# A change to a kernel

A Trainium2 kernel in raw Bass for eight cores. Each change is traced through the code before it is run; then its result is given, and at the end why.

## The inputs

From the reference program:

~~~python
kernel_name = 'mk_prb_d1_jaxref_4096_7b7665'
def setup_inputs(seed: int = 0):
    np.random.seed(seed)
    _w = jnp.asarray
    def _L0_attn_setup():
        import jax, jax.numpy as jnp
        import numpy as np
        K_FACTOR = 0.5
        key = jax.random.key(seed)
        k1, k2, k3, k4 = jax.random.split(key, 4)
        B, S, H, I = (1, 2048, 4096, 11008)
        x = jax.random.normal(k1, (B, S, H), dtype=jnp.float32)
        w_gate = jax.random.normal(k2, (I, H), dtype=jnp.float32) * 0.02
        w_up = jax.random.normal(k3, (I, H), dtype=jnp.float32) * 0.02
        w_down = jax.random.normal(k4, (H, I), dtype=jnp.float32) * 0.02
        return {'x': x, 'w_gate': w_gate, 'w_up': w_up, 'w_down': w_down}
    _L0_attn_in = _L0_attn_setup()
    def _L0_ffn_setup():
        import jax, jax.numpy as jnp
        import numpy as np
        SCALE = 16.0 / 8.0
        key = jax.random.key(seed)
        ks = jax.random.split(key, 6)
        B, S, IN, OUT, E, R = (4, 2048, 4096, 4096, 4, 8)
        x = jax.random.normal(ks[0], (B, S, IN), dtype=jnp.float32)
        W = jax.random.normal(ks[1], (OUT, IN), dtype=jnp.float32) * 0.02
        b = jax.random.normal(ks[2], (OUT,), dtype=jnp.float32) * 0.02
        A = jax.random.normal(ks[3], (E, R, IN), dtype=jnp.float32) * 0.02
        Bm = jax.random.normal(ks[4], (E, OUT, R), dtype=jnp.float32) * 0.02
        Wr = jax.random.normal(ks[5], (E, IN), dtype=jnp.float32) * 0.02
        return {'x': x, 'W': W, 'b': b, 'A': A, 'Bm': Bm, 'Wr': Wr}
    _L0_ffn_in = _L0_ffn_setup()
    _d = {
        "L0_attn_x": _L0_attn_in["x"],
        "L0_attn_w_gate": _L0_attn_in["w_gate"],
        "L0_attn_w_up": _L0_attn_in["w_up"],
        "L0_attn_w_down": _L0_attn_in["w_down"],
        "L0_ffn_W": _L0_ffn_in["W"],
        "L0_ffn_b": _L0_ffn_in["b"],
        "L0_ffn_A": _L0_ffn_in["A"],
        "L0_ffn_Bm": _L0_ffn_in["Bm"],
        "L0_ffn_Wr": _L0_ffn_in["Wr"],
    }
    _x0 = _d["L0_attn_x"]
    _d["L0_attn_x"] = jax.random.normal(jax.random.fold_in(jax.random.key(seed), 1), (2, 4096, 4096), dtype=_x0.dtype)
    del _x0
    return _d
~~~

## The kernel

This version passes the check below. Parts that the changes do not touch are left out, as marked.

~~~python
import numpy as np
import ml_dtypes
import concourse.bass as bass
import concourse.mybir as mybir
from contextlib import ExitStack
from concourse.bass_utils import run_bass_kernel_spmd
F32 = mybir.dt.float32
BF16 = mybir.dt.bfloat16
I16 = mybir.dt.int16
I32 = mybir.dt.int32
AF = mybir.ActivationFunctionType
ALU = mybir.AluOpType
# ... lines 13 to 15 left out
TCORE = 1024
# ... lines 17 to 20 left out
NCP = 43
NU = 2 * NCP
ORDER_GU = (4, 5, 1, 7, 2, 3, 6)
ORDER_OUT = (4, 5, 2, 3, 1, 7, 6)
APOS = {m: i for i, m in enumerate(ORDER_GU)}
S4, S1, B10, B00, B11, B01 = range(6)
GU_SLOT = {4: S4, 5: B11, 1: S1, 7: B10, 2: B00, 3: B11, 6: B01}
QUAD = {B00: (0, 0), B01: (0, 1), B10: (1, 0), B11: (1, 1)}
NOP = 4
NVW = 2 * NOP
NW = 2 * NVW
WK = 8
KBN = (11, 11, 11, 10)
KB0 = (0, 11, 22, 33)
# ... lines 35 to 46 left out
NTA = 4
KEEP = float(II - II // 2)
# ... lines 49 to 61 stand in the diff
    t, g = ITEMS[k]
    if k < 2:
# ... lines 64 to 88 left out
def wo_offset(v, h, n):
    kb, op = divmod(v, NOP)
# ... lines 91 to 93 left out
def build_nc():
    nc = bass.Bass("TRN2", target_bir_lowering=False)
    xd = nc.dram_tensor("x", [TCORE, H], F32, kind="ExternalInput").ap()
    wgu = nc.dram_tensor("wgu", [NU, 2, 2, 128, 2048], BF16, kind="ExternalInput").ap()
    wo = nc.dram_tensor("wo", [WO_SIZE], BF16, kind="ExternalInput").ap()
    lbd = nc.dram_tensor("lb", [128, H], BF16, kind="ExternalInput").ap()
    a36 = nc.dram_tensor("a36", [128, 32 * 36], BF16, kind="ExternalInput").ap()
# ... lines 101 to 113 stand in the diff
        SC = ctx.enter_context(nc.sbuf_tensor("SC", [128, 512], F32))
        PSA = ctx.enter_context(nc.psum_tensor("PSA", [128, 4096], F32))
        XA = BIG[:, 0:57344].rearrange("p (m k t) -> p m k t", m=7, k=16)
# ... lines 117 to 126 left out
        def aout(v, m):
            return BIG[:, D_A[m]:D_A[m] + 512 * KBN[v // NOP]].rearrange("p (k t) -> p k t", t=512)
# ... lines 129 to 131 left out
        OF = OB[:].bitcast(F32)
# ... lines 133 to 137 left out
        CB = [OB[:, 10240 + 4096 * i:14336 + 4096 * i].rearrange("p (j w) -> p j w", j=NJ) for i in range(2)]
        JNKA = OB[:, 18432:19456]
        JNKD = OB[:, 19456:20480]
        PS = [OB[:, 10240 + 3584 * i:13824 + 3584 * i].rearrange("p (m t) -> p m t", m=7) for i in range(2)]
        PR = OB[:, 17408:18432].rearrange("p (q t) -> p q t", q=2)
        MT = OB[:, 18432:20480]
        XNB = [XA[:, APOS[(5, 2)[i // 2]], 8 * (i % 2):8 * (i % 2) + 8, 384:512] for i in range(4)]
# ... lines 145 to 147 left out
        EW = [OF[:, 512 * j:512 * j + 512] for j in range(2)]
# ... lines 149 to 154 left out
        THB = CT[:].bitcast(BF16)[:, 0:TCORE]
# ... lines 156 to 158 left out
        LG = SC[:, 0:288].rearrange("p (j n) -> p j n", n=36)
        QTB = SC[:, 288:416].bitcast(BF16).rearrange("p (j n) -> p j n", n=32)
        GM, GS = SC[:, 416:424], SC[:, 424:432]
        G4 = SC[:, 432:464].rearrange("p (j e) -> p j e", e=4)
        GE = SC[:, 464:496].rearrange("p (j e) -> p j e", e=4)
        TH, SS6 = SC[:, 0:48], SC[:, 48:96]
# ... lines 165 to 171 stand in the diff
        ACC, ACQ, JNK4, EPS = LNS[:, 104:108], LNS[:, 108:112], LNS[:, 112:116], LNS[:, 116:117]
        def bank(i):
            return PSA[:, 512 * (i % 8):512 * (i % 8) + 512]
        def bank16(i):
            return bank(i).bitcast(BF16)
        def gbank(i, k):
            return bank(5 * i + k)
        def wbank(w, grp, j):
            return bank(((0, 1), (2, 3))[(w + grp) % 2][j])
        def obank(v, grp, j):
            return bank(((6, 7, 0, 3), (4, 5, 1, 2))[(v + grp) % 2][j])
# ... lines 183 to 202 stand in the diff
        s_sp = [ctx.enter_context(nc.semaphore(f"s_sp{i}")) for i in range(2)]
        s_sl = [ctx.enter_context(nc.semaphore(f"s_sl{i}")) for i in range(2)]
        s_pst = [ctx.enter_context(nc.semaphore(f"s_pst{i}")) for i in range(2)]
        s_wl = [[ctx.enter_context(nc.semaphore(f"s_wl{b}{i}")) for i in range(6)] for b in range(2)]
        s_ol = [ctx.enter_context(nc.semaphore(f"s_ol{i}")) for i in range(6)]
        s_wys = {q: ctx.enter_context(nc.semaphore(f"s_wys{q}")) for q in QUADRANTS}
        s_al = [ctx.enter_context(nc.semaphore(f"s_al{i}")) for i in range(7)]
        s_lb = [ctx.enter_context(nc.semaphore(f"s_lb{i}")) for i in range(2)]
        s_yl = [ctx.enter_context(nc.semaphore(f"s_yl{i}")) for i in range(3)]
        s_ys = [ctx.enter_context(nc.semaphore(f"s_ys{i}")) for i in range(3)]
        blk = ctx.enter_context(nc.Block())
        def tile_row(t):
            tt, j = t % 2, t // 2
            return 512 * (j // 2) + 256 * tt + 128 * (j % 2)
# ... lines 217 to 227 stand in the diff
                n[i % 2] += 16 * 2 * (GROUPS[ITEMS[i][1]][1] - GROUPS[ITEMS[i][1]][0])
            return n[k % 2]
        @blk.sync
        def _(e):
# ... lines 232 to 243 left out
            def load_unit(i):
                o = i - 2
                if i in (0, 1, NCP, NCP + 1):
                    w = NVW - 1 if i < 2 else NW - 1
                    first = i in (0, NCP)
                    e.wait_ge(s_wp, 14 * w + (2 if first else 12))
                    load_b(i, B10)
                    load_b(i, B00)
                    e.wait_ge(s_wp, 14 * w + (8 if first else 14))
# ... lines 253 to 270 left out
            def load_next_wb(w):
                e.wait_ge(s_wp, 14 * w + 2)
                load_wb(w + 1, B10)
                e.wait_ge(s_wp, 14 * w + 6)
                e.wait_ge(s_ws6, w + 1)
                load_wb(w + 1, B00)
                e.wait_ge(s_wp, 14 * w + 10)
                load_wb(w + 1, B11)
                e.wait_ge(s_wp, 14 * w + 12)
                load_wb(w + 1, B01)
            def load_item(k):
                t, g = ITEMS[k]
                u0, u1 = GROUPS[g]
                if k == 0:
                    e.wait_ge(s_wys["01"], 16 * NOP)
                for i in range(2):
                    e.wait_ge(s_sp[i], 16 * ((u1 + 1 - i) // 2))
                if k >= 2:
                    e.wait_ge(s_dc, k - 1)
                    e.wait_ge(s_ac, k - 1)
# ... lines 291 to 296 left out
            def load_ob(v, s):
                h, n = QUAD[s]
                kb = KBN[v // NOP]
                o = wo_offset(v, h, n)
# ... lines 301 to 310 stand in the diff
                e.dma_start(out=LB[op % 2], in_=lbd[:, 1024 * op:1024 * op + 1024].rearrange("p (n c) -> p n c", n=2)
                            ).then_inc(s_lb[op % 2], 16)
# ... lines 313 to 336 left out
            e.wait_ge(s_pr, 7 * (NCP - 1))
# ... lines 338 to 340 left out
            e.wait_ge(s_pr, 7 * (NCP - 1) + 3)
            load_wb(NVW, B11)
            e.wait_ge(s_pr, 7 * (NCP - 1) + 5)
# ... lines 344 to 350 left out
            for i in range(NCP, NU):
                load_unit(i)
            e.wait_ge(s_pr, 7 * (NU - 1))
            e.wait_ge(s_sb, 2 * (NU - 1))
            load_ob(0, B10)
# ... lines 356 to 366 stand in the diff
            e.wait_ge(s_sb, 2 * NU)
            load_ob(0, B01)
            load_a(0, 7)
            load_a(0, 6)
            for i in range(2):
                e.wait_ge(s_pst[i], 16 * ((NCP + 1 - i) // 2))
            for v in range(NV):
                nxt = v + 1
                kb = v // NOP
# ... lines 376 to 412 left out
        def _(e):
# ... lines 414 to 443 left out
            e.dma_start(out=IDENT[:], in_=idd).then_inc(s_id, 16)
# ... lines 445 to 447 left out
            for q in QUADRANTS:
                e.wait_ge(s_wys[q], 16 * NOP)
            for i in range(NCP):
                e.wait_ge(s_sil, i + 1)
                e.dma_start(out=std[i], in_=SSF[i % 2]).then_inc(s_sp[i % 2], 16)
                if 4 <= i < 12:
# ... lines 454 to 464 stand in the diff
            e.wait_ge(s_wys["01"], 32 * NOP)
            s_load(0)
            s_load(1)
            e.wait_ge(s_wys["00"], 32 * NOP)
# ... lines 469 to 475 stand in the diff
                    add_x(1, c - 4)
            e.wait_ge(s_acc, 256)
            for i in range(2):
                e.wait_ge(s_pst[i], 16 * ((NCP + 1 - i) // 2))
# ... lines 480 to 486 left out
        def _(e):
            def x_transposes(t, q):
# ... lines 489 to 492 left out
                for k in range(8):
                    mm = e.transpose(bank16(4 + n % 3)[:, 128 * k:128 * k + 128], XNB[n % 4][:, k, :], IDENT[:])
                mm.then_inc(s_xtr, 1)
            def logits(t):
# ... lines 497 to 499 left out
                for hc in range(32):
# ... lines 501 to 503 left out
                    mm = e.matmul(bank(7)[:, 36 * jj:36 * jj + 36],
                                  XA[:, APOS[m], kk, 128 * j:128 * j + 128], A36[:, hc, :],
                                  start=(hc == 0), stop=(hc == 31))
                mm.then_inc(s_lgt, 1)
            def q_transposes():
                e.wait_ge(s_qtb, 1)
                for j in range(8):
                    mm = e.transpose(bank16(7)[0:32, 128 * j:128 * j + 128], QTB[:, j, :], IDENT[:])
                mm.then_inc(s_qt, 1)
# ... lines 513 to 516 left out
            def product(i, m, k, start):
                src = gslot(i, GU_SLOT[m])
                for kk in range(16):
                    mm = e.matmul(gbank(i, k), src[:, 128 * kk:128 * kk + 128], XA[:, APOS[m], kk, :],
                                  start=(start and kk == 0), stop=(kk == 15), skip_group_check=not start)
                mm.then_inc(s_pr, 1)
            def unit(i):
                use_bank(i, 0)
                if i == 0:
                    e.wait_ge(s_wd7, NVW)
# ... lines 527 to 532 stand in the diff
                    e.wait_ge(s_xs, 16)
# ... lines 534 to 536 left out
                if i == 0:
                    e.wait_ge(s_wd6, NVW)
                    e.wait_ge(s_xs, 18)
# ... lines 540 to 543 left out
                if i == NCP:
                    e.wait_ge(s_wd6, NW)
                if i == 0:
                    e.wait_ge(s_xs, 20)
# ... lines 548 to 559 left out
            def w_product(w, p):
                b, v = divmod(w, NVW)
                pair, kb = divmod(w, 2)
                m = ORDER_OUT[p]
                grp = p % 2
                what = {4: S4, 5: B11, 2: B00, 3: "S3", 1: B11, 7: B10, 6: B01}[m]
# ... lines 566 to 568 left out
                elif m == 5:
                    e.wait_ge(s_wl[b][W_SLOT[w][B11]], W_LOADED[w][B11])
# ... lines 571 to 577 stand in the diff
                if w == NVW and m == 5:
                    e.wait_ge(s_fy, NCP)
                    e.wait_ge(s_fz, NCP)
                for j in range(2):
                    if m == 4:
                        if w:
                            e.wait_ge(s_wa7 if kb else s_wd7, 2 * (pair + kb - 1) + j + 1)
                    elif m == 5:
                        if w:
                            e.wait_ge(s_wa6 if kb else s_wd6, 2 * (pair + kb - 1) + j + 1)
                    elif m == 2:
                        e.wait_ge(s_wd4 if kb else s_wa4, 2 * pair + j + 1)
                    elif m == 3:
                        e.wait_ge(s_w5, 2 * w + j + 1)
                    elif m == 1:
                        e.wait_ge(s_wd2 if kb else s_wa2, 2 * pair + j + 1)
                    elif m == 7:
                        e.wait_ge(s_wd3 if kb else s_wa3, 2 * pair + j + 1)
                    else:
                        e.wait_ge(s_w1, 2 * w + j + 1)
                    c = 256 * b + 128 * j
                    for k in range(WK):
                        mm = e.matmul(wbank(w, grp, j), XA[:, APOS[m], WK * kb + k, c:c + 128],
# ... lines 601 to 612 stand in the diff
                kb = v // NOP
                n = KBN[kb]
                a, b = aout(v, m), oslot(v, what)
                op = v % NOP
                extra = {2: (QF[:, 512:1024], LB[op % 2][:, 0, :]), 3: (QF[:, 0:512], LB[op % 2][:, 1, :]),
                         1: (QF[:, 0:512], LB[op % 2][:, 0, :]), 6: (QD, LS)}.get(m) if kb == LAST else None
                e.wait_ge(s_al[APOS[m]], 16 * (kb + 1))
                if extra:
                    e.wait_ge(s_ls, op + 1)
                for j in range(NJ):
# ... lines 623 to 638 left out
                    for k in range(n):
                        mm = e.matmul(obank(v, grp, j), a[:, k, 128 * j:128 * j + 128], b[:, 512 * k:512 * k + 512],
                                      start=(start and k == 0),
                                      stop=(k == n - 1 and not extra), skip_group_check=not start)
                    if extra:
                        mm = e.matmul(obank(v, grp, j), extra[0][:, 128 * j:128 * j + 128], extra[1], start=False,
# ... lines 645 to 687 left out
        def _(e):
# ... lines 689 to 703 left out
            def x_out(t, q):
                tt, j = t % 2, t // 2
                e.wait_ge(s_xtr, 4 * t + q + 1)
                m = ((3, 7), (6, 4))[tt][q // 2]
                e.activation(out=XA[:, APOS[m], 8 * (q % 2):8 * (q % 2) + 8, 128 * j:128 * j + 128],
                             in_=bank16(4 + (4 * t + q) % 3).rearrange("p (k t) -> p k t", t=128),
                             func=AF.Copy).then_inc(s_xea, 1)
            def sum_of(t):
                e.wait_ge(s_x[4 + 2 * t], 16)
                e.wait_ge(s_x[5 + 2 * t], 16)
                for q in range(4):
                    e.drain()
                    e.activation(out=JNKX, in_=XB[t][:, 1024 * q:1024 * q + 1024], func=AF.Copy,
                                 accum_out=ACC[:, q:q + 1])
                e.drain()
                e.activation(out=JNK4, in_=ACC, func=AF.Copy, scale=-1.0 / H, accum_out=NMEAN[:, t:t + 1])
# ... lines 720 to 733 left out
            def bisect(it):
                e.wait_ge(s_bm, it + 1)
                for j in range(4, 8):
                    e.drain()
                    mm = e.activation(out=JNKA, in_=CB[1][:, j - 4, :], func=AF.Sign, bias=NTM[:, j:j + 1],
                                      accum_out=C8[:, j:j + 1])
                mm.then_inc(s_ba, 1)
            def count(k, step):
                t, g = ITEMS[k]
                w = gcols(g)
                if step == 0:
                    if k == 0:
                        e.wait_ge(s_th, 1)
                    e.wait_ge(s_ab, k + 1)
                for i in range(NTA * step, NTA * step + NTA):
# ... lines 749 to 751 left out
                    mm = e.activation(out=JNKA[:, 0:w], in_=CB[k % 2][:, j, 0:w], func=AF.Sign,
                                      bias=NEGT[:, c:c + 1], accum_out=CTA[:, c, g:g + 1])
                if step == 3:
                    mm.then_inc(s_ac, 1)
            def gap(n):
                if GAP_BIS <= n < GAP_BIS + NBIS:
                    bisect(n - GAP_BIS)
                for k in range(len(ITEMS)):
                    if 0 <= n - ITEM_GAP[k] < 4:
                        count(k, n - ITEM_GAP[k])
            def y1(i):
                e.wait_ge(s_pr, 7 * i + 1)
# ... lines 764 to 770 stand in the diff
                if i > NCP + 1:
                    e.wait_ge(s_p, i - 1 - NCP)
                if i == NCP:
                    e.wait_ge(s_wys["00"], 32 * NOP)
                e.activation(out=T2[i % 2], in_=gbank(i, 0), func=AF.Copy).then_inc(s_y2, 1)
            def gate_unit(i):
                y1(i)
                if i == 0:
# ... lines 779 to 784 stand in the diff
                if i == 0:
# ... lines 786 to 792 stand in the diff
                e.activation(out=SS[i % 2][:, 1, :], in_=gbank(i, 1), func=AF.Silu).then_inc(s_fz, 1)
                gap(3 * i + 2)
                e.wait_ge(s_f6, i + 1)
                e.activation(out=SS[i % 2][:, 3, :], in_=T2[i % 2], func=AF.Silu).then_inc(s_sil, 1)
# ... lines 797 to 808 left out
                    e.activation(out=D2[j], in_=obank(v, 0, j), func=AF.Copy).then_inc(s_dy2, 1)
# ... lines 810 to 820 stand in the diff
                    normalize(t, 0)
                    normalize(t, 1)
                    x_out(t, 0)
                    normalize(t, 2)
                    x_out(t, 1)
                    normalize(t, 3)
                    x_out(t, 2)
                    x_out(t, 3)
                    return
                if w == NVW:
                    e.wait_ge(s_f6, NCP)
# ... lines 832 to 841 stand in the diff
                for p, q, sem in ((2, "10", s_wa2), (3, "01", s_wa3), (5, "00", s_wa7), (6, "11", s_wa6)):
                    for j in range(2):
                        e.wait_ge(s_wp, 14 * w + 2 * p + j + 1)
# ... lines 845 to 857 stand in the diff
                normalize(t, 1)
                x_out(t, 0)
# ... lines 860 to 866 stand in the diff
            for i in range(NCP):
                gate_unit(i)
            for w in range(NVW, NW):
                w_unit(w)
            for i in range(NCP, NU):
# ... lines 872 to 876 left out
        def _(e):
# ... lines 878 to 884 left out
            def variance(t):
# ... lines 886 to 888 left out
                e.tensor_scalar(out=NMEAN[:, t:t + 1], in0=MV[:, t, 0:1], scalar1=-1.0, scalar2=None, op0=ALU.mult)
                e.tensor_scalar(out=VE[:, t:t + 1], in0=MV[:, t, 1:2], scalar1=1e-5, scalar2=None, op0=ALU.add
# ... lines 891 to 913 stand in the diff
                e.drain()
                e.reduce_max(out=GM, in_=LG[:, :, 0:4], axis=AX.X)
                e.drain()
                e.tensor_tensor(out=G4, in0=LG[:, :, 0:4], in1=GM.unsqueeze(2).broadcast_to([128, 8, 4]),
                                op=ALU.subtract).then_inc(s_gsub, 1)
            def mix():
# ... lines 920 to 928 left out
                for j in range(8):
                    mm = e.tensor_tensor(out=QTB[:, j, :].rearrange("p (e r) -> p e r", r=8),
                                         in0=LG[:, j, 4:36].rearrange("p (e r) -> p e r", r=8),
                                         in1=G4[:, j, :].unsqueeze(2).broadcast_to([128, 4, 8]), op=ALU.mult)
                mm.then_inc(s_qtb, 1)
# ... lines 934 to 936 left out
            def item_magnitude(k):
                t, g = ITEMS[k]
                e.wait_ge(s_ct[k % 2], ct_total(k))
                magnitude(CB[k % 2][:, :, 0:gcols(g)], CB[k % 2][:, :, 0:gcols(g)]).then_inc(s_ab, 1)
# ... lines 941 to 992 left out
            def count(k, step):
# ... lines 994 to 999 left out
                for i in range((NTH - NTA) * step, (NTH - NTA) * step + NTH - NTA):
# ... lines 1001 to 1003 left out
                    mm = e.tensor_scalar(out=JNKD[:, 0:w], in0=CB[k % 2][:, j, 0:w],
# ... lines 1005 to 1008 left out
            def gap(n):
                sample_gap(n)
                for k in range(len(ITEMS)):
                    if 0 <= n - ITEM_GAP[k] < 4:
                        count(k, n - ITEM_GAP[k])
            def threshold():
                e.drain()
                e.reduce_sum(out=SS6[:, NHALF:], in_=CTD, axis=AX.X)
                e.wait_ge(s_ac, len(ITEMS))
                e.reduce_sum(out=SS6[:, 0:NHALF], in_=CTA, axis=AX.X)
                e.drain()
                e.tensor_scalar(out=SS6[:, 0:NHALF], in0=SS6[:, 0:NHALF], scalar1=0.5, scalar2=II / 2 - KEEP,
                                op0=ALU.mult, op1=ALU.add)
                e.tensor_scalar(out=SS6[:, NHALF:], in0=SS6[:, NHALF:], scalar1=KEEP, scalar2=None, op0=ALU.subtract)
                e.drain()
                e.tensor_tensor(out=DD, in0=SS6[:, 0:40], in1=SS6[:, 8:48], op=ALU.subtract)
                e.drain()
                e.tensor_scalar(out=DD, in0=DD, scalar1=1.0, scalar2=None, op0=ALU.max)
                e.drain()
                e.reciprocal(out=DD, in_=DD)
                e.drain()
                e.tensor_tensor(out=FF, in0=SS6[:, 0:40], in1=DD, op=ALU.mult)
                e.drain()
                e.tensor_tensor(out=FF, in0=FF, in1=LO, op=ALU.max)
                e.drain()
                e.tensor_tensor(out=FF, in0=FF, in1=HI, op=ALU.min)
                e.drain()
                e.tensor_tensor(out=FF, in0=FF, in1=WID, op=ALU.mult)
                e.drain()
                e.reduce_sum(out=OFF, in_=FF.rearrange("p (t j) -> p j t", j=8), axis=AX.X)
                e.drain()
                e.tensor_tensor(out=THR, in0=OFF, in1=TH[:, 0:8], op=ALU.add)
# ... lines 1041 to 1048 stand in the diff
                e.drain()
                e.wait_ge(w[B10], n)
                e.wait_ge(w[B00], n)
                e.tensor_tensor(out=gslot(i, S4), in0=gslot(i, B10), in1=gslot(i, B00), op=ALU.subtract
                                ).then_inc(s_sa, 1)
                e.wait_ge(w[B11], n)
                e.tensor_tensor(out=gslot(i, S1), in0=gslot(i, B00), in1=gslot(i, B11), op=ALU.add).then_inc(s_sa, 1)
                e.tensor_tensor(out=gslot(i, B10), in0=gslot(i, B10), in1=gslot(i, B11), op=ALU.add).then_inc(s_sa, 1)
# ... lines 1057 to 1067 left out
            def products(i):
                c = i - NCP
                sl, ps = SS[i % 2], PS[c % 2]
                if c >= 2:
                    e.wait_ge(s_pst[c % 2], 16 * (c // 2))
                e.drain()
                e.tensor_tensor(out=ps[:, APOS[3], :], in0=T3[i % 2], in1=sl[:, 0, :], op=ALU.mult)
                e.tensor_tensor(out=PR[:, 1, :], in0=gbank(i, 0), in1=sl[:, 2, :], op=ALU.mult).then_inc(s_fy, 1)
# ... lines 1076 to 1084 left out
            def unit(i):
                gate = i < NCP
                e.wait_ge(s_pr, 7 * i + 2)
                e.wait_ge(s_y1, i + 1)
                e.tensor_tensor(out=T1[i % 2], in0=T1[i % 2], in1=gbank(i, 1), op=ALU.subtract).then_inc(s_q, 1)
# ... lines 1090 to 1093 left out
                e.wait_ge(s_pr, 7 * i + 3)
# ... lines 1095 to 1098 left out
                if i == NCP - 1:
                    w_s4(NVW)
                elif i + 1 < NU:
                    ahead(i + 1)
                else:
                    out_s4(0)
# ... lines 1105 to 1111 stand in the diff
                    e.wait_ge(s_s0, i - 1)
                e.drain()
                if i == 0:
                    e.wait_ge(s_wys["00"], 16 * NOP)
                elif i == NCP:
                    e.wait_ge(s_wys["11"], 32 * NOP)
# ... lines 1118 to 1122 left out
                e.wait_ge(s_pr, 7 * i + 6)
                e.wait_ge(s_y2, i + 1)
                e.tensor_tensor(out=T2[i % 2], in0=gbank(i, 1), in1=T2[i % 2], op=ALU.subtract).then_inc(s_r, 1)
                e.drain()
                e.tensor_tensor(out=T2[i % 2], in0=T2[i % 2], in1=T1[i % 2], op=ALU.add)
                e.wait_ge(s_pr, 7 * i + 7)
                e.drain()
                e.tensor_tensor(out=T2[i % 2], in0=gbank(i, 4), in1=T2[i % 2], op=ALU.add).then_inc(s_f6, 1)
                if i == 0:
                    e.wait_ge(s_qt, 1)
                    e.tensor_copy(out=QF[0:32, :], in_=bank16(7)[0:32, :]).then_inc(s_qe, 1)
# ... lines 1134 to 1139 left out
            def w_s4(w):
# ... lines 1141 to 1144 left out
                e.tensor_tensor(out=wslot(w, S4), in0=wslot(w, B10), in1=wslot(w, B00), op=ALU.subtract
                                ).then_inc(s_ws4, 1)
            def w_unit(w):
                b, v = divmod(w, NVW)
# ... lines 1149 to 1165 stand in the diff
                        e.wait_ge(s_wp, 14 * w + j + 1)
                        e.tensor_tensor(out=EW[j], in0=wbank(w, 0, j), in1=EW[j], op=ALU.add).then_inc(s_wd4, 1)
                    e.drain()
                else:
                    e.wait_ge(s_wa4, 2 * pair + 2)
                for j in range(2):
                    e.wait_ge(s_wp, 14 * w + 2 + j + 1)
# ... lines 1173 to 1180 stand in the diff
                        e.tensor_tensor(out=yw["10"][:, j, :], in0=wbank(w, 0, j), in1=yw["10"][:, j, :], op=ALU.add
                                        ).then_inc(s_wd2, 1)
                    for j in range(2):
# ... lines 1184 to 1190 stand in the diff
                    ahead(NCP)
                else:
# ... lines 1193 to 1225 stand in the diff
                e.wait_ge(s_ol[slot[B10]], n[B10])
                e.wait_ge(s_ol[slot[B00]], n[B00])
                e.tensor_tensor(out=oslot(v, S4), in0=oslot(v, B10), in1=oslot(v, B00), op=ALU.subtract
                                ).then_inc(s_s4, 1)
            def out_unit(v):
# ... lines 1231 to 1236 left out
                if v == 0:
                    e.wait_ge(s_pr, 7 * NU)
                else:
                    e.wait_ge(s_dp, 28 * v)
                e.wait_ge(s_ol[slot[B11]], n[B11])
# ... lines 1242 to 1289 left out
                    e.tensor_tensor(out=yr(3)[:, j, :], in0=obank(v, 0, j), in1=yr(3)[:, j, :], op=ALU.add
                                    ).then_inc(s_do11, 1)
# ... lines 1292 to 1309 stand in the diff
                unit(i)
            for w in range(NVW, NW):
                w_unit(w)
            for i in range(NCP, NU):
# ... lines 1314 to 1328 left out
    for kb in range(len(KBN)):
# ... lines 1330 to 1344 left out
~~~

## The check

Each version is built for the chip and then run in the instruction-level simulator with its race detector on. The run must end, and the outputs must be finite and agree with the reference within bounds. A version can fail by a data race, a semaphore race, a deadlock, NaN or inf, wrong values, a read of memory that it has not written, or a refusal by the build. The simulator fills memory that was never written with NaN and refuses most reads of bytes that still belong to an earlier tile.

## Change 1, to the kernel above

~~~diff
--- before.py
+++ after.py
@@ -49,13 +49,15 @@
 GAP_SAMPLE = 18
 GAP_BIS = 21
 GAP_COUNT = 30
+W_GAPS_DVE = {0: (129, 130, 131), 2: (132, 133, 134, 135), 4: (136, 137, 138, 139)}
+W_GAPS_ACT = {1: (129, 130, 131), 3: (132, 133, 134, 135), 5: (136, 137, 138, 139)}
 def gcols(g):
     return 256 * (GROUPS[g][1] - GROUPS[g][0])
 def item_gaps():
     out = []
     for k, (t, g) in enumerate(ITEMS):
         ready = 3 * (GROUPS[g][1] + 1)
-        out.append(max(ready, out[-1] + 4) if out else GAP_COUNT)
+        out.append(max(ready, out[-1] + (5 if g < 9 else 4)) if out else GAP_COUNT)
     return out
 ITEM_GAP = item_gaps()
 def item_load_unit(k):
@@ -101,13 +103,13 @@
     idd = nc.dram_tensor("ident", [128, 128], BF16, kind="ExternalInput").ap()
     yd = nc.dram_tensor("y", [TCORE, H], F32, kind="ExternalOutput").ap()
     std = nc.dram_tensor("st", [NCP, 128, 2048], BF16, kind="Internal").ap()
-    pdd = nc.dram_tensor("pd", [NCP, 128, 7 * 512], BF16, kind="Internal").ap()
+    pdd = nc.dram_tensor("pd", [len(KBN), 7, 128, 512 * KBN[0]], BF16, kind="Internal").ap()
     ypd = nc.dram_tensor("yp", [TCORE, H], F32, kind="Internal").ap()
-    thd = nc.dram_tensor("thd", [TCORE], BF16, kind="Internal").ap()
     with ExitStack() as ctx:
         BIG = ctx.enter_context(nc.sbuf_tensor("BIG", [128, 81920], BF16))
         OB = ctx.enter_context(nc.sbuf_tensor("OB", [128, 20480], BF16))
         IDENT = ctx.enter_context(nc.sbuf_tensor("IDENT", [128, 128], BF16))
+        ONES = ctx.enter_context(nc.sbuf_tensor("ONES", [128, 128], BF16))
         CT = ctx.enter_context(nc.sbuf_tensor("CT", [128, 576], F32))
         QF = ctx.enter_context(nc.sbuf_tensor("QF", [128, TCORE], BF16))
         LNS = ctx.enter_context(nc.sbuf_tensor("LNS", [128, 120], F32))
@@ -165,7 +167,6 @@
         DD, FF, WID, LO, HI = (SC[:, 96 + 40 * i:136 + 40 * i] for i in range(5))
         NEGT = SC[:, 296:328]
         MEAN, TMID, NTM, C8, IND, OFF, THR = (SC[:, 328 + 8 * i:336 + 8 * i] for i in range(7))
-        THB8 = SC[:, 384:388].bitcast(BF16)
         BST = LNS[:, 0:48].rearrange("p (a b) -> p a b", b=6)
         MV = LNS[:, 48:64].rearrange("p (j a) -> p j a", a=2)
         VE, LV, RSTD, NMEAN, NMR = (LNS[:, 64 + 8 * i:72 + 8 * i] for i in range(5))
@@ -183,20 +184,20 @@
         names = ("s_id", "s_a36", "s_var", "s_rstd", "s_xn", "s_xtr", "s_xea", "s_xed", "s_lgt", "s_xs", "s_gsub",
                  "s_gexp", "s_qtb", "s_qt", "s_qe", "s_qz",
                  "s_sa", "s_sb", "s_pr", "s_y1", "s_q", "s_y2", "s_fy", "s_fz", "s_fx", "s_f7", "s_f6", "s_s0", "s_r",
-                 "s_sil", "s_ab", "s_bm", "s_ba", "s_th", "s_ac", "s_dc", "s_thr", "s_thd", "s_thb", "s_p",
+                 "s_sil", "s_ab", "s_bm", "s_ba", "s_th", "s_ac", "s_dc", "s_dg", "s_thm", "s_tho", "s_p",
                  "s_ps", "s_s3", "s_s7", "s_s1", "s_s6", "s_s4", "s_ls", "s_dp", "s_dy1", "s_dq", "s_dy2", "s_do10",
                  "s_do01", "s_do00", "s_do11", "s_dt1", "s_dw", "s_eps", "s_acc", "s_wp", "s_wa4", "s_wd4", "s_w5", "s_wa2",
                  "s_wd2", "s_wa3", "s_wd3", "s_w1", "s_wa7", "s_wd7", "s_wa6", "s_wd6", "s_ws4", "s_ws3", "s_ws7",
-                 "s_ws1", "s_ws6")
+                 "s_ws1", "s_ws6", "s_wde")
         S = {n: ctx.enter_context(nc.semaphore(n)) for n in names}
         (s_id, s_a36, s_var, s_rstd, s_xn, s_xtr, s_xea, s_xed, s_lgt, s_xs, s_gsub,
          s_gexp, s_qtb, s_qt, s_qe, s_qz,
          s_sa, s_sb, s_pr, s_y1, s_q, s_y2, s_fy, s_fz, s_fx, s_f7, s_f6, s_s0, s_r,
-         s_sil, s_ab, s_bm, s_ba, s_th, s_ac, s_dc, s_thr, s_thd, s_thb, s_p,
+         s_sil, s_ab, s_bm, s_ba, s_th, s_ac, s_dc, s_dg, s_thm, s_tho, s_p,
          s_ps, s_s3, s_s7, s_s1, s_s6, s_s4, s_ls, s_dp, s_dy1, s_dq, s_dy2, s_do10,
          s_do01, s_do00, s_do11, s_dt1, s_dw, s_eps, s_acc, s_wp, s_wa4, s_wd4, s_w5, s_wa2,
          s_wd2, s_wa3, s_wd3, s_w1, s_wa7, s_wd7, s_wa6, s_wd6, s_ws4, s_ws3, s_ws7,
-         s_ws1, s_ws6) = (S[n] for n in names)
+         s_ws1, s_ws6, s_wde) = (S[n] for n in names)
         s_x = [ctx.enter_context(nc.semaphore(f"s_x{i}")) for i in range(4 + 2 * NTILE)]
         s_w = [[ctx.enter_context(nc.semaphore(f"s_w{i}_{q}")) for q in range(6)] for i in range(2)]
         s_ct = [ctx.enter_context(nc.semaphore(f"s_ct{i}")) for i in range(2)]
@@ -217,11 +218,11 @@
         def evicted(e, n):
             t, q = divmod(n, 4)
             if t >= 4:
-                e.wait_ge(s_xea, 12 + 4 * (t - 4) + q + 1)
-            elif q < 3:
-                e.wait_ge(s_xea, 3 * t + q + 1)
+                e.wait_ge(s_xea, 8 + 4 * (t - 4) + q + 1)
+            elif q < 2:
+                e.wait_ge(s_xea, 2 * t + q + 1)
             else:
-                e.wait_ge(s_xed, t + 1)
+                e.wait_ge(s_xed, 2 * t + q - 1)
         def ct_total(k):
             n = [0, 0]
             for i in range(k + 1):
@@ -301,10 +302,8 @@
                 e.dma_start(out=oslot(v, s), in_=wo[o:o + 128 * 512 * kb].rearrange("(p f) -> p f", p=128)
                             ).then_inc(s_ol[OUT_SLOT[v][s]], 16)
             def load_a(kb, m):
-                c0, n = KB0[kb], KBN[kb]
                 i = APOS[m]
-                e.dma_start(out=aout(NOP * kb, m),
-                            in_=pdd[c0:c0 + n, :, 512 * i:512 * i + 512].rearrange("c p t -> p c t")
+                e.dma_start(out=aout(NOP * kb, m).rearrange("p k t -> p (k t)"), in_=pdd[kb, i, :, 0:512 * KBN[kb]]
                             ).then_inc(s_al[i], 16)
             def load_lora(v):
                 op = v % NOP
@@ -356,11 +355,13 @@
             load_ob(0, B00)
             for i in range(2):
                 e.wait_ge(s_pst[i], 16 * ((KBN[0] + 1 - i) // 2))
-            for m in (4, 5, 2, 3):
+            for m in (4, 5):
                 e.wait_ge(s_pr, 7 * (NU - 1) + D_FREE[m])
                 load_a(0, m)
-                if m == 3:
-                    load_ob(0, B11)
+            e.wait_ge(s_pr, 7 * (NU - 1) + 4)
+            load_ob(0, B11)
+            load_a(0, 2)
+            load_a(0, 3)
             e.wait_ge(s_pr, 7 * (NU - 1) + D_FREE[1])
             load_a(0, 1)
             e.wait_ge(s_pr, 7 * (NU - 1) + 7)
@@ -454,11 +455,6 @@
                     add_x(0, i - 4)
             w_store(NOP)
             w_store(NOP + 1)
-            e.wait_ge(s_thr, 1)
-            with nc.allow_non_contiguous_dma(reason="one threshold a row"):
-                e.dma_start(out=thd.rearrange("(j p) -> p j", p=128), in_=THB8).then_inc(s_thd, 16)
-            e.wait_ge(s_thd, 16)
-            e.dma_start(out=THB, in_=thd.rearrange("(o n) -> o n", o=1).broadcast_to([128, TCORE])).then_inc(s_thb, 16)
             w_store(NOP + 2)
             w_store(NOP + 3)
             e.wait_ge(s_wys["10"], 32 * NOP)
@@ -469,7 +465,9 @@
             e.wait_ge(s_wys["11"], 32 * NOP)
             for c in range(NCP):
                 e.wait_ge(s_ps, c + 1)
-                e.dma_start(out=pdd[c], in_=PS[c % 2].rearrange("p m t -> p (m t)")).then_inc(s_pst[c % 2], 16)
+                kb, k = divmod(c, KBN[0])
+                e.dma_start(out=pdd[kb, :, :, 512 * k:512 * k + 512].rearrange("m p t -> p m t"), in_=PS[c % 2]
+                            ).then_inc(s_pst[c % 2], 16)
                 if c + 2 < NCP:
                     s_load(c + 2)
                 if 4 <= c < 12:
@@ -527,6 +525,8 @@
                 e.wait_ge(s_sa, 3 * i + 1)
                 product(i, 4, 0, True)
                 use_bank(i, 1)
+                if i == NCP + 1:
+                    e.wait_ge(s_tho, 2)
                 if i == NCP:
                     e.wait_ge(s_wd7, NW)
                 if i == 0:
@@ -571,7 +571,7 @@
                 elif m != 2:
                     e.wait_ge({3: s_ws3, 1: s_ws1, 7: s_ws7, 6: s_ws6}[m], w + 1)
                 if w == 0 and m in (5, 2, 1, 7, 6):
-                    e.wait_ge(s_xs, 5 + {5: 1, 2: 2, 1: 3, 7: 4, 6: 5}[m])
+                    e.wait_ge(s_xs, {5: 4, 2: 5, 1: 6, 7: 8, 6: 10}[m])
                 if w == NVW and m == 4:
                     e.wait_ge(s_f7, NCP - 1)
                     e.wait_ge(s_f6, NCP - 1)
@@ -601,12 +601,20 @@
                                       rhs[:, 512 * k:512 * k + 512], start=(k == 0 and m not in (2, 3)),
                                       stop=(k == WK - 1), skip_group_check=m in (2, 3))
                     mm.then_inc(s_wp, 1)
+            def spread_thresholds():
+                e.wait_ge(s_dg, 1)
+                for c in range(8):
+                    mm = e.matmul(bank(5 + c // 4)[:, 128 * (c % 4):128 * (c % 4) + 128], ONES[:],
+                                  JNKD[:, 128 * c:128 * c + 128], start=True, stop=True)
+                mm.then_inc(s_thm, 1)
             def w_unit(w):
                 tile = 4 + w // 2 if w < NVW and w % 2 else None
                 for p in range(7):
                     w_product(w, p)
                     if tile is not None and 2 <= p < 6:
                         x_transposes(tile, p - 2)
+                    if w == NW - 1 and p == 3:
+                        spread_thresholds()
                 if tile is not None:
                     logits(tile)
             def out_product(v, m, what, grp, start):
@@ -764,7 +772,7 @@
                 if i >= 2:
                     e.wait_ge(s_f6, i - 1)
                 if i in (0, NCP):
-                    e.wait_ge(s_wd7, NVW if i == 0 else NW)
+                    e.wait_ge(s_wde, NOP if i == 0 else 2 * NOP)
                 e.activation(out=T1[i % 2], in_=gbank(i, 0), func=AF.Copy).then_inc(s_y1, 1)
             def y2(i):
                 e.wait_ge(s_pr, 7 * i + 5)
@@ -779,6 +787,7 @@
                     e.wait_ge(s_gsub, 1)
                     e.activation(out=GE, in_=G4, func=AF.Exp).then_inc(s_gexp, 1)
                 gap(3 * i)
+                gap(3 * i + 1)
                 if i >= 2:
                     e.wait_ge(s_sp[i % 2], 16 * (i // 2))
                 e.wait_ge(s_f7, i + 1)
@@ -786,7 +795,6 @@
                     e.wait_ge(s_wys["11"], 16 * NOP)
                     e.wait_ge(s_wys["10"], 16 * NOP)
                 e.activation(out=SS[i % 2][:, 0, :], in_=T3[i % 2], func=AF.Silu).then_inc(s_s0, 1)
-                gap(3 * i + 1)
                 y2(i)
                 e.activation(out=SS[i % 2][:, 2, :], in_=gbank(i, 0), func=AF.Silu).then_inc(s_fy, 1)
                 e.wait_ge(s_r, i + 1)
@@ -810,11 +818,10 @@
             def w_unit(w):
                 b, v = divmod(w, NVW)
                 pair, kb = divmod(w, 2)
-                n = 3 * (NCP + v)
                 if kb:
                     if b:
-                        for i in range(3):
-                            gap(n + i)
+                        for n in W_GAPS_ACT.get(v, ()):
+                            gap(n)
                         return
                     t = 4 + v // 2
                     squares_of(t)
@@ -832,10 +839,8 @@
                 for j in range(2):
                     e.wait_ge(s_wp, 14 * w + j + 1)
                     if pair:
-                        e.wait_ge(s_wd7, 2 * pair)
+                        e.wait_ge(s_wde, pair)
                     e.activation(out=EW[j], in_=wbank(w, 0, j), func=AF.Copy).then_inc(s_wa4, 1)
-                if b:
-                    gap(n)
                 if w == NVW:
                     for i in range(2):
                         e.wait_ge(s_sp[i], 16 * ((NCP + 1 - i) // 2))
@@ -845,13 +850,8 @@
                         if pair:
                             e.wait_ge(s_wys[q], 16 * pair)
                         e.activation(out=YW[b][q][:, j, :], in_=wbank(w, p % 2, j), func=AF.Copy).then_inc(sem, 1)
-                    if p == 3:
-                        if b:
-                            gap(n + 1)
-                        else:
-                            sum_of(4 + v // 2)
-                if b:
-                    gap(n + 2)
+                    if p == 3 and not b:
+                        sum_of(4 + v // 2)
             for t in range(4):
                 rstd(t)
                 normalize(t, 0)
@@ -860,7 +860,6 @@
                 normalize(t, 2)
                 x_out(t, 1)
                 normalize(t, 3)
-                x_out(t, 2)
             e.wait_ge(s_eps, 1)
             for w in range(NVW):
                 w_unit(w)
@@ -891,23 +890,26 @@
                                 ).then_inc(s_var, 1)
             def x_out(t):
                 tt, j = t % 2, t // 2
-                e.wait_ge(s_xtr, 4 * t + 4)
                 m = (7, 4)[tt]
-                e.tensor_copy(out=XA[:, APOS[m], 8:16, 128 * j:128 * j + 128],
-                              in_=bank16(4 + (4 * t + 3) % 3).rearrange("p (k t) -> p k t", t=128)).then_inc(s_xed, 1)
-            def x_sums(j):
+                for q in (2, 3):
+                    e.wait_ge(s_xtr, 4 * t + q + 1)
+                    e.tensor_copy(out=XA[:, APOS[m], 8 * (q - 2):8 * (q - 2) + 8, 128 * j:128 * j + 128],
+                                  in_=bank16(4 + (4 * t + q) % 3).rearrange("p (k t) -> p k t", t=128)
+                                  ).then_inc(s_xed, 1)
+            def x_sum(j, m):
                 def of(m):
                     return XA[:, APOS[m], :, 128 * j:128 * j + 128]
+                a, b, op = {5: (3, 7, ALU.add), 2: (6, 4, ALU.add), 1: (3, 4, ALU.add), 7: (7, 4, ALU.subtract),
+                            6: (6, 3, ALU.subtract)}[m]
+                e.tensor_tensor(out=of(m), in0=of(a), in1=of(b), op=op).then_inc(s_xs, 1)
+            def x_sums(j, which=(5, 2, 1, 7, 6)):
                 for q in range(4):
                     evicted(e, 8 * j + q)
                     evicted(e, 8 * j + 4 + q)
                 e.wait_ge(s_lgt, 2 * j + 2)
                 e.drain()
-                e.tensor_tensor(out=of(5), in0=of(3), in1=of(7), op=ALU.add).then_inc(s_xs, 1)
-                e.tensor_tensor(out=of(2), in0=of(6), in1=of(4), op=ALU.add).then_inc(s_xs, 1)
-                e.tensor_tensor(out=of(1), in0=of(3), in1=of(4), op=ALU.add).then_inc(s_xs, 1)
-                e.tensor_tensor(out=of(7), in0=of(7), in1=of(4), op=ALU.subtract).then_inc(s_xs, 1)
-                e.tensor_tensor(out=of(6), in0=of(6), in1=of(3), op=ALU.subtract).then_inc(s_xs, 1)
+                for m in which:
+                    x_sum(j, m)
             def gates():
                 e.wait_ge(s_lgt, 8)
                 e.tensor_copy(out=LG, in_=bank(7)[:, 0:288].rearrange("p (j n) -> p j n", n=36))
@@ -1041,8 +1043,16 @@
                 e.drain()
                 e.tensor_scalar(out=THR.bitcast(I32), in0=THR.bitcast(I32), scalar1=-65536, scalar2=None,
                                 op0=ALU.bitwise_and)
-                e.drain()
-                e.tensor_copy(out=THB8, in_=THR).then_inc(s_thr, 1)
+            def diagonals():
+                e.drain()
+                for c in range(8):
+                    mm = e.tensor_scalar(out=JNKD[:, 128 * c:128 * c + 128], in0=IDENT[:], scalar1=THR[:, c:c + 1],
+                                         scalar2=None, op0=ALU.mult)
+                mm.then_inc(s_dg, 1)
+            def thresholds():
+                e.wait_ge(s_thm, 1)
+                for t in range(2):
+                    e.tensor_copy(out=THB[:, 512 * t:512 * t + 512], in_=bank(5 + t)).then_inc(s_tho, 1)
             def ahead(i):
                 w = s_w[i % 2]
                 n = 16 * (i // 2 + 1)
@@ -1105,7 +1115,8 @@
                 if i == 0:
                     gates()
                 elif i == NCP:
-                    e.wait_ge(s_thb, 16)
+                    thresholds()
+                    e.drain()
                     mask(0)
                 e.wait_ge(s_pr, 7 * i + 4)
                 if gate and i >= 2:
@@ -1149,17 +1160,19 @@
                 pair, kb = divmod(w, 2)
                 slot, n = W_SLOT[w], W_LOADED[w]
                 yw = YW[b]
-                g = 3 * (NCP + v)
+                gaps = W_GAPS_DVE.get(v, ()) if b else ()
                 if w == NVW:
                     e.wait_ge(s_pr, 7 * NCP)
                 elif w:
                     e.wait_ge(s_wp, 14 * w)
-                if b and v == 4:
-                    threshold()
                 e.wait_ge(s_wl[b][slot[B11]], n[B11])
                 e.wait_ge(s_wl[b][slot[B01]], n[B01])
                 e.tensor_tensor(out=wslot(w, "S3"), in0=wslot(w, B01), in1=wslot(w, B11), op=ALU.subtract
                                 ).then_inc(s_ws3, 1)
+                if w == 0:
+                    for m in (7, 6):
+                        x_sum(0, m)
+                        x_sum(1, m)
                 e.tensor_tensor(out=wslot(w, B10), in0=wslot(w, B10), in1=wslot(w, B11), op=ALU.add).then_inc(s_ws7, 1)
                 if kb:
                     for j in range(2):
@@ -1173,8 +1186,10 @@
                     e.tensor_tensor(out=EW[j], in0=EW[j], in1=wbank(w, 1, j), op=ALU.subtract).then_inc(s_w5, 1)
                 e.tensor_tensor(out=wslot(w, B11), in0=wslot(w, B00), in1=wslot(w, B11), op=ALU.add).then_inc(s_ws1, 1)
                 e.tensor_tensor(out=wslot(w, B01), in0=wslot(w, B00), in1=wslot(w, B01), op=ALU.add).then_inc(s_ws6, 1)
-                if b:
-                    gap(g)
+                for n in gaps[:2]:
+                    gap(n)
+                if w == NW - 2:
+                    threshold()
                 if kb:
                     for j in range(2):
                         e.wait_ge(s_wp, 14 * w + 4 + j + 1)
@@ -1184,7 +1199,17 @@
                         e.wait_ge(s_wp, 14 * w + 6 + j + 1)
                         e.tensor_tensor(out=yw["01"][:, j, :], in0=wbank(w, 1, j), in1=yw["01"][:, j, :], op=ALU.add
                                         ).then_inc(s_wd3, 1)
-                e.wait_ge(s_wp, 14 * w + 8)
+                    e.drain()
+                    e.tensor_tensor(out=yw["11"], in0=yw["11"], in1=yw["01"], op=ALU.add)
+                    e.drain()
+                    e.tensor_tensor(out=yw["11"], in0=yw["11"], in1=yw["10"], op=ALU.subtract)
+                for j in range(2):
+                    e.wait_ge(s_wp, 14 * w + 8 + j + 1)
+                    e.tensor_tensor(out=EW[j], in0=wbank(w, 0, j), in1=EW[j], op=ALU.add).then_inc(s_w1, 1)
+                if kb:
+                    e.drain()
+                    for j in range(2):
+                        e.tensor_tensor(out=yw["00"][:, j, :], in0=yw["00"][:, j, :], in1=EW[j], op=ALU.add)
                 if w == NVW - 1:
                     ahead(0)
                 elif w == NW - 1:
@@ -1193,33 +1218,25 @@
                     w_s4(w + 1)
                 if kb:
                     e.drain()
-                    e.tensor_tensor(out=yw["11"], in0=yw["11"], in1=yw["01"], op=ALU.add)
-                    e.drain()
-                    e.tensor_tensor(out=yw["11"], in0=yw["11"], in1=yw["10"], op=ALU.subtract)
-                for j in range(2):
-                    e.wait_ge(s_wp, 14 * w + 8 + j + 1)
-                    e.tensor_tensor(out=EW[j], in0=wbank(w, 0, j), in1=EW[j], op=ALU.add).then_inc(s_w1, 1)
-                if b:
-                    gap(g + 1)
-                if kb:
-                    e.drain()
-                    for j in range(2):
-                        e.tensor_tensor(out=yw["00"][:, j, :], in0=yw["00"][:, j, :], in1=EW[j], op=ALU.add)
-                        e.tensor_tensor(out=yw["11"][:, j, :], in0=yw["11"][:, j, :], in1=EW[j], op=ALU.add)
-                    e.drain()
                     for j in range(2):
                         e.wait_ge(s_wp, 14 * w + 10 + j + 1)
                         e.tensor_tensor(out=yw["00"][:, j, :], in0=wbank(w, 1, j), in1=yw["00"][:, j, :], op=ALU.add
                                         ).then_inc(s_wd7, 1)
                     for j in range(2):
+                        mm = e.tensor_tensor(out=yw["11"][:, j, :], in0=yw["11"][:, j, :], in1=EW[j], op=ALU.add)
+                    mm.then_inc(s_wde, 1)
+                    e.drain()
+                    for j in range(2):
                         e.wait_ge(s_wp, 14 * w + 12 + j + 1)
                         e.tensor_tensor(out=yw["11"][:, j, :], in0=wbank(w, 0, j), in1=yw["11"][:, j, :], op=ALU.add
                                         ).then_inc(s_wd6, 1)
-                if b:
-                    gap(g + 2)
-                elif v == 4:
+                for n in gaps[2:]:
+                    gap(n)
+                if w == NW - 2:
+                    diagonals()
+                if not b and v == 4:
                     x_sums(2)
-                elif v == 7:
+                elif not b and v == 7:
                     x_sums(3)
             def out_s4(v):
                 slot, n = OUT_SLOT[v], OUT_LOADED[v]
@@ -1292,18 +1309,18 @@
             e.memset(QF[:], 0.0).then_inc(s_qz, 1)
             e.wait_ge(s_qz, 1)
             e.memset(QF[32:33, :], 1.0)
+            e.memset(ONES[:], 1.0)
             e.memset(EPS, 1e-5).then_inc(s_eps, 1)
             for t in range(4):
                 stats(t)
                 variance(t)
                 if t:
                     x_out(t - 1)
-                if t == 3:
-                    x_sums(0)
+            x_sums(0, (5, 2, 1))
             x_out(3)
             e.wait_ge(s_xn, 8)
             w_s4(0)
-            x_sums(1)
+            x_sums(1, (5, 2, 1))
             for w in range(NVW):
                 w_unit(w)
             for i in range(NCP):
~~~

### Trace

1. Hunks in order.
 - Constants: `W_GAPS_DVE` and `W_GAPS_ACT` are added, and item spacing becomes 5 for g < 9.
 - DRAM: `pdd` is re-laid as [4, 7, 128, 5632] and `thd` goes. SBUF: `ONES` is added and `THB8` goes.
 - Semaphores: `s_thr`, `s_thd`, `s_thb` become `s_dg`, `s_thm`, `s_tho`; `s_wde` is new. `evicted` is recounted.
 - Sync queue: `load_a` reads the new layout; the first A loads and B11 are reordered.
 - The store queue loses the threshold round trip and writes the new `pdd`.
 - PE: a wait on `s_tho` at unit 44, new `s_xs` numbers, and `spread_thresholds` on banks 5 and 6.
 - ACT: `s_wde` waits, `gap(3*i+1)` earlier, gaps in W units moved, `x_out(t, 2)` dropped for t < 4.
 - DVE: two evictions per early tile, sums split, diagonals and thresholds added, W-unit order changed, `ONES` memset.

2. Evictions. ACT now does q = 0, 1 for tiles 0 to 3, so `s_xea` ends that phase at 8. DVE does q = 2, 3, so `s_xed` rises by 2 a tile.
 - `evicted`: t=0, q=2 waits xed 1; q=3 waits 2; t=3, q=3 waits 8; t=4, q=0 waits xea 9. Each matches its producer.
 - Destination: ACT's formula gives m = (7, 4)[tt] and columns 8*(q%2); DVE uses 8*(q-2), the same.
 - DVE reaches `x_out(0)` after `variance(1)`, which ACT needs for `rstd(1)`, so no cycle appears.

3. Sums. Does PE's number table match the increments?
 - `x_sums(0, (5,2,1))` gives 1 to 3 and `x_sums(1, ...)` gives 4 to 6. `w_unit(0)` then issues 7 for tile pairs 0 and 1 (7, 8) and 6 for both (9, 10).
 - PE waits `{5: 4, 2: 5, 1: 6, 7: 8, 6: 10}`; each is the later column's increment.
 - Sum 7 is in place and sum 5 reads 7 earlier on the same engine. The x_sums wait on `s_lgt` 4 covers the logits' reads.
 - x_sums(2) and (3) bring 11 to 20, so unit 0's waits 16, 18, 20 keep their meaning.

4. Item schedule. `GROUPS` and `ITEMS` are left out. CB has 1024 columns per j, which suggests 11 groups of at most 4 chunks and 22 items.
 - On that reading the starts are 30, 35, ..., 115 for k = 17, then 123, 127, 132, 136. The last step is 139, exactly the last entry of both gap tables. Item 19 covers 127 to 130, split between unit 42 and the W units.
 - DVE tables use v = 0, 2, 4; ACT tables use v = 1, 3, 5, on the `kb` branch that reads them.

5. Could the later ACT counts deadlock with `load_item(21)`, which waits `s_ac` 20? Item 19 finishes on ACT at w=9.
 - ACT's w=9 branch waits on no PE product of w=9. ACT w=8 needs, beside earlier work, only PE w=8, and DVE w=8 now issues its `s_w1` adds before `w_s4(9)`. Even a load placed early on the sync queue does not close a cycle.
 - `threshold()` at w=14 waits all `s_ac`; ACT's w=13 counts precede w=14 there, and the DVE wait `s_wa4` there lies downstream of them. It closes.

6. `gap(3*i+1)` now comes before ACT's `s_f7` wait and `s_s0` increment. Can DVE need `s_s0` of unit i before supplying `s_ab` or `s_bm`? The printed DVE wait is `e.wait_ge(s_s0, i - 1)`, two units back, and `s_y1` is already posted. DVE's gap position is left out, but that gap already had to precede y2.

7. W-unit reordering on DVE.
 - RAW on EW in an even unit: `s_w5` writes EW and the `s_w1` add reads it with no drain. The wait is 14w+9; PE's product 3 waits `s_w5` at 2w+j+1, so 14w+9 implies completion. That is needed, since the Trainium skill's VectorE page says program order alone does not make such a read safe.
 - Odd unit: a drain precedes `yw["11"] += yw["01"]`, another precedes the subtract, another precedes the `yw["00"]` add, and another precedes the `s_wd7` adds. `yw["11"] += EW` is followed by a drain before the `s_wd6` adds.
 - ACT's writes of `yw["11"]` at w-1 precede: PE's m=5 waits `s_wa6`, and DVE has passed 14w+4.
 - Dropping the wait 14w+8 before `w_s4`/`ahead` costs nothing, because 14w+10 now stands first.

8. `s_wde`: one increment per odd unit, 4 then 8. ACT waits `pair` before rewriting EW: at w=2 it needs 1, posted at w=1 after the last EW read. `y1` waits 4 and 8, also past that read. DVE's reads of `yw["10"]` and `yw["01"]` precede the increment as well, so ACT's next overwrite is ordered.

9. Threshold spread. `THR` is masked to bf16 bits, so `IDENT * THR[:, c]` in bf16 is exact. Ones transposed times the diagonal puts THR[n, c] on every partition at column 128*c+n, the old (j p) order.
 - Operands: bf16 SBUF inputs, fp32 PSUM output 128 wide, a fp32 [128, 1] scalar; all legal. Each `start=True` clears bits only, and each group is complete, so four share a bank safely (the skill's PSUM page).
 - `ONES` is memset on DVE long before `s_dg`, with drains between.
 - JNKD lies inside `MT`; `mask(0)` comes after `thresholds()`, which waits `s_thm`, so PE has finished reading. JNKA's ACT writes ended before `s_ac`.

10. Banks 5 and 6. Unit 42 uses 210 % 8 = 2, so banks 2 to 6. PE waited `s_fy`, `s_fz` at 43 in w=8, and bank 6's reader is DVE's f6, before `s_dg`. The reader of k=3 is left out. W units of b=1 use banks 0 to 3 only.
 - Unit 43 uses 7, 0, 1, 2, 3. Unit 44 uses 4, 5, 6, 7, 0, and `e.wait_ge(s_tho, 2)` stands before its product into k=1, bank 5. That excludes a collision with DVE's copies.
 - Cycle check: `s_dg` comes at the end of DVE w=14, needing no PE w=15 work; `s_thm` comes in w=15; DVE waits it in unit 43. No loop.
 - THB covers CT, whose counters were last read in `threshold()`.

11. `pdd`. c=0 gives (0,0), c=22 gives (2,0), c=42 gives (3,9); KBN 11, 11, 11, 10 agrees. Store and load shapes are [128,7,512] and [128, 512*n]; the last block reads 5120, all written. Partitions stay outermost on both sides. `s_pst` counts are unchanged.

12. First A loads. Products are awaited at +4 for m=2 and 3 in place of `D_FREE`, which is left out. XA slots free in GU order, 8192 each: after three products 24576, while four A blocks of 5632 need 22528. If the blocks are laid out in that order, +4 is enough. The old B11 load followed `D_FREE[3]`; its new wait is explicit.

13. Space: 163840 + 40960 + 256 + 256 + 2304 + 2048 + 480 + 2048 = 212192 bytes, under about 212,800, with about 600 left. Further tensors in left-out lines cannot be ruled out, but the printed run of lines shows none.

14. Weighing: no fault was found. The riskiest new access is PE's use of banks 5 and 6 with DVE's later copy, closed by `e.wait_ge(s_tho, 2)` and `e.wait_ge(s_thm, 1)`. Among what remains open are `D_FREE` and the unseen gap positions. The forecast is that the version passes.

Verdict before the run: it passes the check (chance of passing: 80 in 100).

### Result

The version passed the check. It also gave the right result on a Trainium2 chip.

## Why change 1 passed

A near version failed with a data race:

~~~text
PsumBankConflict: PSUM bank conflict (core 0): PE WRITE(PSA) and the earlier DVE READ(PSA) both use PSUM bank 5, partitions 0-31, and nothing orders them: the earlier instruction is DVE instruction #1164 and engine PE is only synchronized with DVE instructions through #1162.
Prior Instruction I-26167 : DVE TensorCopy out=[dt.bfloat16@CT_set:[[1152, 128], [1, 512]]] in=[dt.float32@PSA_set+2560:[[4096, 128], [1, 512]]] 
[cut]
~~~

From that version to this one:

~~~diff
--- before.py
+++ after.py
@@ -185,5 +185,5 @@
                  "s_gexp", "s_qtb", "s_qt", "s_qe", "s_qz",
                  "s_sa", "s_sb", "s_pr", "s_y1", "s_q", "s_y2", "s_fy", "s_fz", "s_fx", "s_f7", "s_f6", "s_s0", "s_r",
-                 "s_sil", "s_ab", "s_bm", "s_ba", "s_th", "s_ac", "s_dc", "s_dg", "s_thm", "s_p",
+                 "s_sil", "s_ab", "s_bm", "s_ba", "s_th", "s_ac", "s_dc", "s_dg", "s_thm", "s_tho", "s_p",
                  "s_ps", "s_s3", "s_s7", "s_s1", "s_s6", "s_s4", "s_ls", "s_dp", "s_dy1", "s_dq", "s_dy2", "s_do10",
                  "s_do01", "s_do00", "s_do11", "s_dt1", "s_dw", "s_eps", "s_acc", "s_wp", "s_wa4", "s_wd4", "s_w5", "s_wa2",
@@ -194,5 +194,5 @@
          s_gexp, s_qtb, s_qt, s_qe, s_qz,
          s_sa, s_sb, s_pr, s_y1, s_q, s_y2, s_fy, s_fz, s_fx, s_f7, s_f6, s_s0, s_r,
-         s_sil, s_ab, s_bm, s_ba, s_th, s_ac, s_dc, s_dg, s_thm, s_p,
+         s_sil, s_ab, s_bm, s_ba, s_th, s_ac, s_dc, s_dg, s_thm, s_tho, s_p,
          s_ps, s_s3, s_s7, s_s1, s_s6, s_s4, s_ls, s_dp, s_dy1, s_dq, s_dy2, s_do10,
          s_do01, s_do00, s_do11, s_dt1, s_dw, s_eps, s_acc, s_wp, s_wa4, s_wd4, s_w5, s_wa2,
@@ -526,4 +526,6 @@
                 product(i, 4, 0, True)
                 use_bank(i, 1)
+                if i == NCP + 1:
+                    e.wait_ge(s_tho, 2)
                 if i == NCP:
                     e.wait_ge(s_wd7, NW)
@@ -1051,5 +1053,5 @@
                 e.wait_ge(s_thm, 1)
                 for t in range(2):
-                    e.tensor_copy(out=THB[:, 512 * t:512 * t + 512], in_=bank(5 + t))
+                    e.tensor_copy(out=THB[:, 512 * t:512 * t + 512], in_=bank(5 + t)).then_inc(s_tho, 1)
             def ahead(i):
                 w = s_w[i % 2]
~~~

The weakest place is the borrowed PSUM: `spread_thresholds` fills banks 5 and 6, DVE copies them into `THB` in unit 43, and PE soon returns to those banks. `gbank` gives unit 43 banks 7, 0, 1, 2, 3 and unit 44 banks 4, 5, 6, 7, 0, so unit 44's products into k = 1 and k = 2 rewrite banks 5 and 6.

What keeps it right is `e.wait_ge(s_tho, 2)` ahead of the product into k = 1, met by `.then_inc(s_tho, 1)` on each of the two copies. One wait serves bank 6 too, since PE issues that product later.

The near version lacked both. Its message names the read exactly: DVE TensorCopy from `PSA_set+2560`, which is 5 × 512, into `CT_set`, the first copy. The PE write is cut from the message; by `wbank` and `gbank` the first PE write to bank 5 after the fill is unit 44's k = 1 product. PE was ordered only through DVE #1162, the copy being #1164, so no other wait reached it.

The rule is in the message and in the skill's PSUM page: different engines on one bank and quadrant must be ordered. The page says hardware raises an error there rather than stalling. The near version on a chip: not run.

The trace in hindsight. The forecast was right. Step 10 decided it: unit 44's banks, the wait before k = 1, and the cycle check all recount, and it names the very pair the near version raced on. One number in step 4 is false on its own reading: ten groups of 4 give `GROUPS[8][1]` = 36, so `ready` is 111 for k = 16 and k = 17 starts at 116, not 115; the later starts 123, 127, 132 and 136 and the last step 139 still hold, so its conclusion stands. Step 13's total recounts to 212192 bytes, about 600 under about 212,800.

Step 4 guessed `GROUPS` and `ITEMS`; step 6 rested on unseen DVE gap positions, step 10 on the unseen reader of k = 3, step 12 on `D_FREE` and the A layout. The pass settles that none of these broke the run in the simulator, and the chip's right result agrees; it does not show the guessed values.

To carry over. When a change borrows PSUM banks that the rotation leaves idle, compute which later unit first writes each bank again, and check that its engine waits on the borrower's last read, not only on the borrower's fill.
